# A change to a kernel

A Trainium2 kernel in raw Bass. Each change is traced through the code before it is run; then its result is given, and at the end why.

## The inputs

The reference program's inputs, by name, type and shape:

~~~text
L0_attn_a_x: float32 [2, 1024, 128]
L0_attn_a_time_maa_x: float32 [1, 1, 128]
L0_attn_a_time_maa_w: float32 [1, 1, 128]
L0_attn_a_time_maa_k: float32 [1, 1, 128]
L0_attn_a_time_maa_v: float32 [1, 1, 128]
L0_attn_a_time_maa_r: float32 [1, 1, 128]
L0_attn_a_maa_w1: float32 [128, 128]
L0_attn_a_maa_w2: float32 [4, 32, 128]
L0_attn_a_decay_w1: float32 [128, 64]
L0_attn_a_decay_w2: float32 [64, 128]
L0_attn_a_time_decay: float32 [1, 1, 128]
L0_attn_a_time_faaaa: float32 [1, 16, 1, 1, 8]
L0_attn_a_Wr: float32 [128, 128]
L0_attn_a_Wk: float32 [128, 128]
L0_attn_a_Wv: float32 [128, 128]
L0_attn_a_Wo: float32 [128, 128]
L0_attn_a_ln_g: float32 [128]
L0_attn_a_ln_b: float32 [128]
L0_attn_b_w_qkv: float32 [3072, 128]
L0_attn_b_w_out: float32 [128, 1024]
L0_attn_b_b_out: float32 [128]
L0_ffn_gate_w: float32 [128, 32]
L0_ffn_shared_gate_w: float32 [128, 256]
L0_ffn_shared_up_w: float32 [128, 256]
L0_ffn_shared_down_w: float32 [256, 128]
L0_ffn_routed_gate_w: float32 [32, 128, 256]
L0_ffn_routed_up_w: float32 [32, 128, 256]
L0_ffn_routed_down_w: float32 [32, 256, 128]
~~~

## The kernel

This version passes the check below. Parts that the changes do not touch are left out, as marked.

~~~python
from contextlib import ExitStack
import concourse.bass as bass
from concourse import mybir
F32 = mybir.dt.float32
BF16 = mybir.dt.bfloat16
I32 = mybir.dt.int32
U32 = mybir.dt.uint32
ALU = mybir.AluOpType
ACT = mybir.ActivationFunctionType
AX = mybir.AxisListType.X
P = 128
C = 128
BATCH = 2
SEQ = 1024
TOK = BATCH * SEQ
TILES = TOK // P
CHUNK = 512
CT = CHUNK // P
STEPS = TOK // CHUNK
HALVES = SEQ // CHUNK
EPS = 1e-5
ARENA = 23808
BACK_AT = ARENA - TOK
HEADS_A = 16
# ... lines 25 to 28 left out
D_B = 64
# ... lines 30 to 33 left out
EXPERTS = 32
INNER = 256
WROW = 2 * INNER + INNER // P * C
SLOT_ROWS = 32
SLOTS = 96
SIDE = P // SLOT_ROWS
RUNS = SLOTS * SLOT_ROWS // P
ROW = C + 1
ROUNDER = 2.0 ** 23
assert SLOTS >= TOK // SLOT_ROWS + EXPERTS - 1 and RUNS % 8 == 0
CONST = {}
# ... lines 45 to 53 left out
        self.eng, self.sem, self.n, self.moving = eng, sem, 0, 0
# ... lines 55 to 63 left out
def hybrid_block(nc, w, out):
    with ExitStack() as ctx:
# ... lines 66 to 69 left out
        psum = ctx.enter_context(nc.psum_tensor("psum", [P, 8 * 512], F32))
        bank = [psum[:, i * 512:i * 512 + 512] for i in range(8)]
        experts = sb("experts", [P, EXPERTS * WROW])
        x_tok = sb("x_tok", [P, TOK])
        const = sb("const", [P, CONST["pick"][0]])
        vectors = sb("vectors", [P, 9])
        gate_w = sb("gate_w", [P, EXPERTS])
# ... lines 77 to 79 left out
        place_col = sb("place_col", [P, 1])
# ... lines 81 to 87 left out
        arena = sb("arena", [P, ARENA])
        used = [0]
        def carve(n):
            at = used[0]
            used[0] += n
            assert used[0] <= ARENA, used[0]
            return arena[:, at:at + n]
        def constant(name):
            at, width = CONST[name]
            return const[:, at:at + width]
        ident = constant("ident")
# ... lines 99 to 101 left out
        loaded, loaded_later, loaded_turned = sem("loaded"), sem("loaded_later"), sem("loaded_turned")
        loaded_x, loaded_experts = sem("loaded_x"), sem("loaded_experts")
        ids = sem("ids")
        zero_row, zeroed, stored = sem("zero_row"), sem("zeroed"), sem("stored")
        dve_chain, act_chain, pool_chain = sem("dve_chain"), sem("act_chain"), sem("pool_chain")
        ln_var, ln_rstd = sem("ln_var"), sem("ln_rstd")
        def tiles_of(ap):
            return ap.rearrange("p (a b) -> p a b", b=C)
        def over(col):
            return col.unsqueeze(2).to_broadcast([P, CT, C])
        mean, var, rstd = (stat[:, CT * i:CT * i + CT] for i in range(3))
        def norm_first(dve, chain, src, centred, square):
# ... lines 114 to 117 left out
            dve.tensor_scalar(var, var, 1.0 / C, EPS, ALU.mult, ALU.add).then_inc(ln_var, 1)
        def norm_last(dve, centred, target, n):
            dve.wait_ge(ln_rstd, n + 1)
# ... lines 121 to 125 left out
        def norm_power(pool, n, var=var, rstd=rstd):
            pool.wait_ge(ln_var, n + 1)
            pool.tensor_tensor(rstd, var, constant("half")[:, 0:CT], ALU.pow).then_inc(ln_rstd, 1)
# ... lines 129 to 134 left out
        wrkvo = carve(4 * C)
        wv_turned, wo_turned = carve(C), carve(C)
        ln_turned = carve(2)
        a_heads, a_spread, a_rows = carve(P), carve(2 * P), carve(2 * P)
        a_decay = carve(1)
# ... lines 140 to 152 stand in the diff
            "y yt yn yn_t yn_copied o added").split()}
        XT_BANK, MISC, WIDE, YB, OB = bank[0], bank[1], bank[2:6], bank[6], bank[7]
        HALF = N_A // 2
        def after(eng, signal, count):
            if count > 0:
                eng.wait_ge(signal, count)
        def turned(columns):
            return columns.rearrange("p (h q j) -> p j q h", q=2, j=4)
        def a_pe(pe):
            def turn_x(c):
                pe.wait_ge(s["xn"], c + 1)
                pe.wait_ge(s["rows"], 1)
# ... lines 165 to 168 left out
                i.then_inc(s["xt"], 1)
# ... lines 170 to 200 left out
            def spread_rows(c, q):
# ... lines 202 to 208 left out
                for j in range(HALF):
                    rows = slice(32 * j, 32 * j + 32)
# ... lines 211 to 246 left out
            pe.matmul(MISC[:, 0:1], constant("head_ones"), t_decay, start=True, stop=True).then_inc(s["decay_in"], 1)
# ... lines 248 to 252 left out
            for c in range(-2, STEPS + 1):
# ... lines 254 to 260 left out
                    mix_out(c + 1)
                if back:
                    turn_y(c - 1)
                if now:
# ... lines 265 to 270 stand in the diff
                    decay_out(c + 1)
                if now:
# ... lines 273 to 284 stand in the diff
                    turn_x(c + 2)
                if next_:
                    project(c + 1, 2)
                if later_:
# ... lines 289 to 291 left out
        def a_act(act):
            chain = Chain(act, act_chain)
            def norm_x(c):
                act.wait_ge(s["shift"], c + 1)
                after(act, s["xt"], c)
# ... lines 297 to 299 left out
                i.then_inc(s["xn"], 1)
            def copy_x(c):
                x = a_x[c % 2]
                act.wait_ge(s["xt"], c + 1)
# ... lines 304 to 308 left out
                act.activation(x[:, 1:CHUNK + 1], XT_BANK[:, :], ACT.Copy).then_inc(s["xs"], 1)
# ... lines 310 to 313 left out
            def shift_mixed(c):
                act.wait_ge(s["wf"], c + 1)
                after(act, s["proj"], 3 * c)
                for f in (2, 3):
                    act.activation(a_t[f], WIDE[f][:, :], ACT.Identity, bias=(maa_v, maa_r)[f - 2]).then_inc(s["shifted"], 1)
# ... lines 319 to 362 left out
            act.activation(w1_before, w1, ACT.Copy, scale=maa_x).then_inc(s["mixers"], 1)
# ... lines 364 to 374 left out
            act.activation(a_decay[:, 0:1], MISC[:, 0:1], ACT.Copy, scale=1.0 / N_A).then_inc(s["decay_mean"], 1)
            act.wait_ge(s["decay_mean"], 1)
            act.wait_ge(s["rows_in"], 1)
            act.activation(a_rows, XT_BANK[:, 0:2 * P], ACT.Copy).then_inc(s["rows"], 1)
            norm_x(0)
            for c in range(-2, STEPS + 1):
# ... lines 381 to 383 left out
                    copy_y(c - 1)
                if next_:
                    shift_mixed(c + 1)
                if now:
# ... lines 388 to 399 stand in the diff
                if later_:
                    copy_x(c + 2)
                if next_:
                    projected(c + 1, 2)
                if later_:
                    mix(c + 2)
        def a_pool(pool):
            def power(which, c, seen):
                pool.wait_ge(s[("var", "var_y")[which]], seen)
                pool.tensor_tensor(a_rstd[which][c], a_stats[which][c][:, 1:2 * CT:2], constant("half")[:, 0:CT], ALU.pow)\
# ... lines 410 to 416 left out
            def mixed(c, f):
                pool.wait_ge(s["shifted"], 2 * c + f - 1)
                pool.wait_ge(s["xx"], c + 1)
                pool.tensor_tensor(a_t[f], a_t[f], a_xx, ALU.mult).then_inc(s["tv"], 1)
            def products(c):
                pool.wait_ge(s["rkv"], 3 * c + 3)
                after(pool, s["diag_in"], c)
                pool.tensor_tensor(a_ruk, a_r[c % 2], a_k[c % 2], ALU.mult).then_inc(s["ruk"], 1)
            def weigh(c, m):
                pool.wait_ge(s["state"], N_A * c + m + 1)
                after(pool, s["picked"], 2 * c + (m >= HALF))
                pool.tensor_tensor(a_g[m % HALF], a_r[c % 2], a_state[:, m, 0:CHUNK], ALU.mult).then_inc(s["g"], 1)
            def diagonal(c):
                pool.wait_ge(s["diag"], c + 1)
                pool.tensor_tensor(a_diag, a_diag, a_v[c % 2], ALU.mult).then_inc(s["dv"], 1)
# ... lines 432 to 436 left out
            difference(0)
            mixed(0, 2)
            mixed(0, 3)
            difference(1)
# ... lines 441 to 446 stand in the diff
                    weigh(c, 1)
                if next_:
                    mixed(c + 1, 2)
                    mixed(c + 1, 3)
# ... lines 451 to 463 left out
        def a_dve(dve):
            chain = Chain(dve, dve_chain)
            def statistics(which, c):
                src = x_tok[:, c * CHUNK:c * CHUNK + CHUNK] if which == 0 else XT_BANK
# ... lines 468 to 475 left out
                var = a_stats[which][c][:, 1:2 * CT:2]
                dve.tensor_scalar(var, var, EPS, None, ALU.add).then_inc(s[("var", "var_y")[which]], 1)
            def shift(which, c, seen):
                dve.wait_ge(s[("rstd", "rstd_y")[which]], seen)
                dve.scalar_tensor_tensor(a_shift[which][c], a_stats[which][c][:, 0:2 * CT:2], -1.0, a_rstd[which][c],
                                         ALU.mult, ALU.mult).then_inc(s[("shift", "shift_y")[which]], 1)
# ... lines 482 to 495 left out
            def key_value(c, m):
                if m % HALF == 0:
                    dve.wait_ge(s["rkv"], 3 * c + 2)
                    dve.wait_ge(s["rowed"], 2 * c + m // HALF + 1)
                after(dve, s["state"], N_A * c + m - HALF + 1)
                dve.tensor_tensor(a_kv[m % HALF], a_k[c % 2], WIDE[m % HALF][:, :], ALU.mult).then_inc(s["kv"], 1)
            def scan(c, m):
# ... lines 503 to 505 left out
                dve.tensor_tensor_scan(a_state[:, m, 1:CHUNK + 1], a_d[c % 2], a_kv[m % HALF], a_state[:, m, 0:1],
                                       ALU.mult, ALU.add).then_inc(s["state"], 1)
            def add_output(c):
                dve.wait_ge(s["o"], c + 1)
                chunk = x_tok[:, c * CHUNK:c * CHUNK + CHUNK]
                dve.tensor_tensor(chunk, chunk, OB[:, :], ALU.add).then_inc(s["added"], 1)
# ... lines 512 to 518 left out
            chain(dve.tensor_scalar(by_head(dw2[0:DECAY, :]),
                                    dw2_mean[0:DECAY, 0:HEADS_A].unsqueeze(2).to_broadcast([DECAY, HEADS_A, N_A]),
                                    1.0 / N_A, None, ALU.mult))
            dve.tensor_copy(dw2_mean[0:DECAY, :], dw2[0:DECAY, :]).then_inc(s["weights"], 1)
            for c in (1, 2):
                statistics(0, c)
                shift(0, c, c + 1)
            mixed(0, 0)
            mixed(0, 1)
            dve.reduce_sum(place_col[:, 0:1], constant("later"), AX).then_inc(ids, 1)
            dve.wait_ge(ids, 1)
            chain(dve.tensor_scalar(place_col[:, 0:1], place_col[:, 0:1], -1.0, -1.0, ALU.mult, ALU.add))
            chain(dve.tensor_scalar(spare[:, :], constant("slot_no")[:, 0:RUNS], float(P), float(TOK), ALU.mult, ALU.add))
# ... lines 532 to 543 stand in the diff
                if c == 1:
                    shift(0, 3, 4)
                if now:
                    scan(c, 2)
                if back:
                    statistics(1, c - 1)
                if now:
                    scan(c, 3)
# ... lines 552 to 557 stand in the diff
                    key_value(c, 6)
                    key_value(c, 7)
                    for m in range(HALF, N_A):
# ... lines 561 to 585 stand in the diff
        f_gxt = [carve(P) for _ in range(2)]
        f_sg, f_sh = ([a[:, i * INNER:i * INNER + INNER] for i in range(2)] for a in f_gated)
# ... lines 588 to 624 stand in the diff
            pe.matmul(bank[0][:, :], later_bf, f_one_hot[:, :], start=True, stop=True).then_inc(t["rank"], 1)
            def shared_in(c):
                done(pe, "h", 2 * c)
                for n in (0, 2, 1, 3):
                    pe.matmul(bank[2 + n][:, :], shared_up[:, n * P:n * P + P], f_xt[:, c * CHUNK:c * CHUNK + CHUNK],
                              start=True, stop=True).then_inc(t["shared"], 1)
            def shared_out(c):
                done(pe, "h", 2 * c + 2)
                done(pe, "down", c)
                for i in range(CT):
                    for half in range(2):
                        mm = pe.matmul(bank[6][:, i * C:i * C + C], f_h[half][:, i * P:i * P + P],
                                       shared_down[:, half * C:half * C + C], start=(half == 0), stop=(half == 1))
# ... lines 638 to 643 stand in the diff
            done(pe, "rows", 1)
            pe.wait_ge(loaded_experts, 16 * EXPERT_LOADS)
            expert_at = {}
            def find(s):
                expert_at[s] = pe.value_load(f_slot_at[0:1, SIDE * s:SIDE * s + 1], min_val=0, max_val=(EXPERTS - 1) * WROW)
# ... lines 649 to 651 left out
            def turn_in(s):
                pe.wait_ge(slot_in[s % 8], 16 * (RUNS // 8 * k + s // 8 + 1))
                pe.transpose(bank[s % 2][:, 0:P], f_gx[s % 8][:, 0:C], ident).then_inc(t["gx_t"], 1)
            def gate_up(s):
# ... lines 656 to 659 left out
                for j, weights in enumerate(side_weights(s, 0, 2 * INNER)):
                    rows = slice(SLOT_ROWS * j, SLOT_ROWS * j + SLOT_ROWS)
                    mm = pe.matmul(bank[2 + s % 2][rows, :], f_gxt[s % 2][:, rows], weights, start=True, stop=True)
                mm.then_inc(t["gu"], 1)
            def turn_h(s):
                done(pe, "sh", s + 1)
                for half in range(2):
                    part = slice(half * P, half * P + P)
                    mm = pe.transpose(bank[4 + s % 2][:, part], f_sh[s % 2][:, part], ident)
                mm.then_inc(t["sh_t"], 1)
            def down(s):
                done(pe, "sht", s + 1)
                done(pe, "y_copied", s - 1)
                for half in range(2):
                    for j, weights in enumerate(side_weights(s, 2 * INNER + half * C, C)):
                        rows = slice(half * P + SLOT_ROWS * j, half * P + SLOT_ROWS * j + SLOT_ROWS)
                        mm = pe.matmul(bank[6 + s % 2][SLOT_ROWS * j:SLOT_ROWS * j + SLOT_ROWS, 0:C], f_sht[s % 2][:, rows],
                                       weights, start=(half == 0), stop=(half == 1))
                mm.then_inc(t["y"], 1)
            for s in range(-1, RUNS + 2):
# ... lines 680 to 685 left out
                if 0 <= s - 2:
                    down(s - 2)
                if 0 <= s - 1 < RUNS:
                    turn_h(s - 1)
        def f_act(act, k):
# ... lines 691 to 701 stand in the diff
                    done(act, "h", 2 * (c - 1) + n + 1)
                    act.activation(f_gated[n], bank[2 + n][:, :], ACT.Silu).then_inc(t["gated"], 1)
            def copy_in(s):
                done(act, "gx_t", s + 1)
                done(act, "gu", s - 1)
                act.activation(f_gxt[s % 2], bank[s % 2][:, 0:P], ACT.Copy).then_inc(t["gxt"], 1)
            def gate(s):
                done(act, "gu", s + 1)
                done(act, "sh", s - 1)
                act.activation(f_sg[s % 2], bank[2 + s % 2][:, 0:INNER], ACT.Silu).then_inc(t["sg"], 1)
            def copy_y(s):
                done(act, "y", s + 1)
                after(act, returned[s % 4], 16 * (RUNS // 4 * k + s // 4))
                act.activation(f_gy[s % 4], bank[6 + s % 2][:, 0:C], ACT.Copy).then_inc(t["y_copied"], 1)
            def copy_weights(s):
                done(act, "y", s - 4)
                at = act.value_load(f_slot_at[0:1, SIDE * s + 1:SIDE * s + 2], min_val=0, max_val=(EXPERTS - 1) * WROW)
                act.activation(f_w_act[s % 5], experts[:, bass.ds(at, WROW)], ACT.Copy).then_inc(t["w_act"], 1)
            done(act, "rows", 1)
# ... lines 721 to 723 left out
            for s in range(-1, RUNS + 2):
                if s + 1 < RUNS:
                    copy_in(s + 1)
                if 0 <= s and s + 2 < RUNS:
                    copy_weights(s + 2)
                if 0 <= s < RUNS:
# ... lines 730 to 780 stand in the diff
            chain(dve.tensor_tensor_scan(f_upto, constant("tile_reset"), bank[1][:, :], 0.0, ALU.mult, ALU.add))
            chain(dve.tensor_scalar(f_tiles, by(f_upto)[:, :, TILES - 1], SLOT_ROWS / 2 - 0.5, 1.0 / SLOT_ROWS,
                                    ALU.add, ALU.mult))
            chain(dve.tensor_scalar(f_tiles, f_tiles, ROUNDER, None, ALU.add))
            chain(dve.tensor_scalar(f_tiles, f_tiles, ROUNDER, None, ALU.subtract))
            chain(dve.tensor_tensor_scan(f_upto_slot, f_ones, f_tiles, 0.0, ALU.mult, ALU.add))
            chain(dve.tensor_tensor(f_first, f_upto_slot, f_tiles, ALU.subtract))
            chain(dve.tensor_scalar(f_first, f_first, float(SLOT_ROWS), None, ALU.mult))
            done(dve, "rank", 1)
            chain(dve.tensor_tensor(f_place, f_upto, bank[0][:, :], ALU.add))
            chain(dve.tensor_tensor(by(f_place), by(f_place), spread(f_first), ALU.add))
            chain(dve.tensor_tensor(f_place, f_place, f_one_hot[:, :], ALU.mult))
            chain(dve.reduce_sum(f_place_row, f_place.rearrange("p (e i) -> p i e", e=EXPERTS), AX))
            dve.tensor_copy(f_row[:, :], f_place_row).then_inc(t["placed"], 1)
            def product_shared(c):
                done(dve, "y_shared", c)
                for n in range(2):
                    done(dve, "shared", 4 * c + 2 * n + 2)
                    done(dve, "gated", 2 * c + n + 1)
                    dve.tensor_tensor(f_h[n], f_gated[n], bank[4 + n][:, :], ALU.mult).then_inc(t["h"], 1)
            def add_shared(c):
# ... lines 802 to 814 stand in the diff
                    product_shared(c + 1)
            def product(s):
                done(dve, "sg", s + 1)
                done(dve, "sh_t", s - 1)
                dve.tensor_tensor(f_sh[s % 2], f_sg[s % 2], bank[2 + s % 2][:, INNER:2 * INNER], ALU.mult)\
                   .then_inc(t["sh"], 1)
            def copy_h(s):
                done(dve, "sh_t", s + 1)
                done(dve, "y", s - 1)
                dve.tensor_copy(f_sht[s % 2], bank[4 + s % 2][:, 0:INNER]).then_inc(t["sht"], 1)
            def copy_weights(s):
                done(dve, "y", s - 4)
                at = dve.value_load(f_slot_at[0:1, SIDE * s + 2:SIDE * s + 3], min_val=0, max_val=(EXPERTS - 1) * WROW)
                dve.tensor_copy(f_w_dve[s % 5], experts[:, bass.ds(at, WROW)]).then_inc(t["w_dve"], 1)
# ... lines 829 to 839 left out
            done(dve, "down", STEPS)
        def add_experts(dve, k, c):
            dve.wait_ge(gathered[c], 16 * (k + 1))
            part = slice(c * CHUNK, c * CHUNK + CHUNK)
            return dve.tensor_tensor(x_tok[:, part], x_tok[:, part], f_back[:, part], ALU.add)
        def f_pool(pool, k):
# ... lines 846 to 859 stand in the diff
            for i in range(TILES):
                pool.indirect_dma_start(out=sorted_x[k], out_offset=bass.IndirectOffsetOnAxis(ap=f_row[:, i:i + 1], axis=0),
                                        in_=f_xs[:, i, :], in_offset=None).then_inc(scattered, 16)
            def address(s):
                pool.wait_ge(slot_in[s % 8], 16 * (RUNS // 8 * k + s // 8 + 1))
                pool.tensor_copy(f_to[:, s:s + 1], f_gx[s % 8][:, C:ROW]).then_inc(t["to"], 1)
# ... lines 866 to 874 left out
        def f_sp(sp, k):
            def done(eng, name, count):
                if count > 0:
                    eng.wait_ge(t[name], PER[name] * k + count)
            def weights(s):
                done(sp, "y", s - 5)
                at = sp.value_load(f_slot_at[0:1, SIDE * s + 3:SIDE * s + 4], min_val=0, max_val=(EXPERTS - 1) * WROW)
                sp.dma_start(f_w[s % 6], w["experts"][:, bass.ds(at, WROW)]).then_inc(w_slot[s % 6], 16)
# ... lines 883 to 891 left out
            sp.wait_ge(scattered, 16 * TILES * (k + 1))
# ... lines 893 to 903 left out
        used[0] = 0
# ... lines 905 to 922 left out
        for level in range(1, LEVELS + 1):
            width = TOK // 2 ** level
# ... lines 925 to 941 left out
        S, Y, Z = bank[2:4], bank[4:6], bank[6:8]
# ... lines 943 to 954 left out
        def packed(level, side, dst, b):
# ... lines 956 to 961 left out
            if level < 4:
                pairs = half.rearrange("p r (g two k) -> p r g two k", two=2, k=16)
                to = dst[:, level, :, 0:64] if level == 2 else dst[:, 3, :, 0:32]
# ... lines 965 to 984 left out
        def b_pe(pe):
            def turn_x(c):
                pe.wait_ge(h["xn"], c + 1)
                after(pe, h["x"], c)
                for i in range(CT):
                    mm = pe.transpose(bank[7][:, i * P:i * P + P], b_norm[c][:, i * C:i * C + C], ident)
# ... lines 991 to 1007 left out
            def project_last(n):
                at = n // PAIRS * CHUNK + 3 * P
                bank_free("in", n, 4)
                for which, x in enumerate((b_odd, b_even)):
                    mm = pe.matmul(ring("in", n, 4)[:, which * P:which * P + P], b_w[n % 2][:, which * P:which * P + P],
                                   x[:, at:at + P], start=True, stop=True)
                mm.then_inc(h["proj"], 1)
            def values(n):
                b = n // PAIRS
                for i in range(TILES_B):
# ... lines 1018 to 1021 left out
                    mm = pe.matmul(ring("in", n, 5 + i // 4)[:, i % 4 * P:i % 4 * P + P], x, b_w[n % 2][:, 2 * P:3 * P],
# ... lines 1023 to 1025 left out
            def scores(n, part):
# ... lines 1027 to 1031 left out
                count = part.stop - part.start
                for head in range(2):
                    rows = slice(head * D_B, head * D_B + D_B)
                    mask = mask_bf[rows, rough * 64:rough * 64 + 64].unsqueeze(1).to_broadcast([D_B, count, 64])
                    pe.matmul(S[head][:, 0:64 * count], pair_bf[rows, :], mask, start=True, stop=False)
                for i in range(part.start, part.stop):
                    for r in range(2):
                        for head in range(2):
                            rows = slice(head * D_B, head * D_B + D_B)
                            at = (i - part.start) * 64
                            mm = pe.matmul(S[head][64 * r:64 * r + 64, at:at + 64], qk_block(b_q, i, r)[rows],
                                           qk_block(b_k, i, r)[rows], start=False, stop=(i == part.stop - 1))
                mm.then_inc(h["scored"], 1)
            def weighted(n, part):
# ... lines 1046 to 1051 left out
                for i in range(part.start, part.stop):
                    for head in range(2):
                        for r in range(2):
                            rows, out = slice(64 * r, 64 * r + 64), slice(64 * head, 64 * head + 64)
# ... lines 1056 to 1058 left out
                if not rough:
                    after(pe, h["z_out"], n)
                    for head in range(2):
                        for r in range(2):
                            rows, out = slice(64 * r, 64 * r + 64), slice(64 * head, 64 * head + 64)
                            mm = pe.matmul(Z[r][out], b_ones[rows], b_e[n % 2][rows, head * CHUNK:head * CHUNK + CHUNK],
                                           start=True, stop=False)
                else:
                    for i in range(part.start, part.stop):
                        for head in range(2):
                            for r in range(2):
                                rows, out = slice(64 * r, 64 * r + 64), slice(64 * head, 64 * head + 64)
                                for cols, place in places(r, i):
                                    mm = pe.matmul(place(Z[r][out]), b_ones[rows], e[rows, head, i - part.start, cols],
                                                   start=False, stop=last_place(r, i, cols))
                mm.then_inc(h["summed"], 1)
            def project_out(n):
                pe.wait_ge(h["normed"], n + 1)
                pe.wait_ge(wo_in[n % 2], 16 * (n // 2) + 16)
                for i in range(SEQ // P):
                    if i % 4 == 0:
                        bank_free("out", n, i // 4)
                    mm = pe.matmul(ring("out", n, i // 4)[:, i % 4 * C:i % 4 * C + C], b_yn[:, i * P:i * P + P],
# ... lines 1082 to 1125 left out
        def b_act(act):
# ... lines 1127 to 1142 left out
            def drain(n, j):
                act.wait_ge(h["proj"], IN * n + j + 1)
                src = ring("in", n, j)
                if j < 4:
# ... lines 1147 to 1149 left out
                    act.activation((b_q, b_k)[which][:, part * CHUNK:part * CHUNK + CHUNK], src, ACT.Copy,
                                   scale=(D_B ** -0.5, 1.0)[which]).then_inc(h["drained"], 1)
# ... lines 1152 to 1203 left out
        def b_dve(dve, chain):
            def statistics(c):
# ... lines 1206 to 1212 left out
                var = b_stats[c][:, 1:2 * CT:2]
                dve.tensor_scalar(var, var, EPS, None, ALU.add).then_inc(ln_var, 1)
            def shift(c):
# ... lines 1216 to 1218 left out
            def pool_first(c):
                dve.wait_ge(h["x"], c + 1)
                two = half_columns(b_x, c).rearrange("p i (n two) -> p i n two", two=2)
                to = b_pool[1][:, c * CHUNK // 2:(c + 1) * CHUNK // 2].rearrange("p (i n) -> p i n", i=8)
                dve.tensor_tensor(to, two[:, :, :, 0], two[:, :, :, 1], ALU.add).then_inc(h["pooled"], 1)
            def pool_rest(b):
                for level in range(2, LEVELS + 1):
                    dve.wait_ge(h["pooled"], pooled_up_to(level - 1, b))
                    two = b_pool[level - 1].rearrange("p (b n two) -> p b n two", b=2, two=2)[:, b]
                    to = b_pool[level].rearrange("p (b n) -> p b n", b=2)[:, b]
# ... lines 1229 to 1361 left out
        LOADS, LATER_LOADS, TURNED_LOADS = len(loads), len(later), len(turned_loads)
# ... lines 1363 to 1436 left out
        at, width = CONST[name]
# ... lines 1438 to 1449 left out
    put("tile_start", (P * np.arange(float(TILES)))[None])
# ... lines 1451 to 1461 left out
    col = lambda v: np.ascontiguousarray(v.reshape(C, 1))
# ... lines 1463 to 1494 left out
~~~

## The check

Each version is built for the chip and then run in the instruction-level simulator with its race detector on. The run must end, and the outputs must be finite and agree with the reference within bounds. A version can fail by a data race, a semaphore race, a deadlock, NaN or inf, wrong values, a read of memory that it has not written, or a refusal by the build. The simulator fills memory that was never written with NaN and refuses most reads of bytes that still belong to an earlier tile. The race detector takes semaphore waits and drains, with what follows from them, as order. Queue order serves between TensorE's matmuls and transposes, except in the row-tile case below; on another engine it does not order a compute instruction's write after an earlier compute instruction's read, whatever the distance. It also counts as data races, when nothing orders them, two engines on one PSUM bank and 32-partition quadrant, reads included; two matmuls from different row tiles of one tiling mode into one bank and quadrant; and two Pool instructions in which different Q7 cores both read or both write the same 16 partitions, the cores being counted from each operand's start partition. A wait on an engine's compute instruction covers its earlier compute instructions. Most reads of SBUF or PSUM bytes last written under another tensor's name are refused, padding included.

## Change 1, to the kernel above

~~~diff
--- before.py
+++ after.py
@@ -140,13 +140,16 @@
         a_bn, a_stats = carve(CT * 6), [[carve(2 * CT) for _ in range(STEPS)] for _ in range(2)]
         a_rstd, a_shift = ([[carve(CT) for _ in range(STEPS)] for _ in range(2)] for _ in range(2))
         a_xn, a_yn = carve(CHUNK), carve(CHUNK)
+        F_ROWS_AT, F_SMALL_AT = used[0], ARENA - 400
         a_x = [carve(CHUNK + 1) for _ in range(2)]
         a_xx, a_mix, a_th = carve(CHUNK), carve(CHUNK), carve(CHUNK)
         a_t = [carve(CHUNK) for _ in range(4)]
+        F_ROWS_END = used[0]
         a_d, a_k, a_v, a_r = ([carve(CHUNK) for _ in range(2)] for _ in range(4))
         a_kv, a_g = [carve(CHUNK) for _ in range(4)], [carve(CHUNK) for _ in range(4)]
         a_state = carve(N_A * (CHUNK + 1)).rearrange("p (m t) -> p m t", m=N_A)
         a_ruk, a_diag, a_y, a_ynt = (carve(CHUNK) for _ in range(4))
+        assert used[0] <= F_SMALL_AT, used[0]
         s = {n: sem("a_" + n) for n in (
             "heads weights mixers spread rows_in rows decay_in decay_mean var rstd shift var_y rstd_y shift_y xn xt xs xx "
             "mix_in mix wf tw shifted tv hidden th dlog d proj rkv rowed kv state g picked ruk diag_in diag dv dvacc "
@@ -265,6 +268,8 @@
                     diagonal(c)
                 if next_:
                     decay_hidden(c + 1)
+                if c == STEPS:
+                    front_turn(pe, 0, 1)
                 if now:
                     spread_rows(c, 1)
                 if next_:
@@ -273,12 +278,19 @@
                     pick(c, 0)
                 if back:
                     turn_back(c - 1)
+                if c == STEPS - 1:
+                    front_turn(pe, 0, 0)
+                if c == STEPS:
+                    front_logits(pe, 0, 1)
                 if next_:
                     project(c + 1, 0)
                 if back:
                     if c == 1:
                         pe.wait_ge(loaded_turned, TURNED_LOADS * 16)
                     project_y(c - 1)
+                if c == STEPS - 1:
+                    pe.wait_ge(loaded_later, LATER_LOADS * 16)
+                    front_logits(pe, 0, 0)
                 if next_:
                     project(c + 1, 1)
                 if later_:
@@ -388,12 +400,19 @@
                     copy_diagonal(c)
                 if later_ and c + 2 > 0:
                     norm_x(c + 2)
+                if c == STEPS - 1:
+                    front_norm(act, 0, 0)
+                if c == STEPS:
+                    front_copy(act, 0, 1)
                 if next_:
                     hidden(c + 1)
                     decay(c + 1)
                 if back:
                     norm_y(c - 1)
                     copy_back(c - 1)
+                if c == STEPS - 1:
+                    front_norm(act, 0, 1)
+                    front_copy(act, 0, 0)
                 if next_:
                     projected(c + 1, 0)
                     projected(c + 1, 1)
@@ -441,6 +460,11 @@
             for c in range(STEPS + 1):
                 now, next_, later_ = c < STEPS, c + 1 < STEPS, c + 2 < STEPS
                 back = 1 <= c
+                if c == STEPS - 1:
+                    front_power(pool, 0, 0)
+                    front_power(pool, 0, 1)
+                if c == STEPS:
+                    front_power(pool, 0, 2)
                 if now:
                     products(c)
                     weigh(c, 0)
@@ -532,12 +556,23 @@
             dve.tensor_scalar(spare[:, :], spare[:, :], place_col[:, 0:1], None, ALU.add).then_inc(ids, 1)
             for c in range(STEPS + 1):
                 now, next_, back = c < STEPS, c + 1 < STEPS, 1 <= c
+                if c == STEPS - 1:
+                    front_statistics(dve, chain, 0)
+                    front_statistics(dve, chain, 1)
+                if c == STEPS:
+                    route(dve, chain, 0, 0)
                 if now:
                     first_states(c, 0)
                     for m in range(HALF):
                         key_value(c, m)
+                    if c == STEPS - 1:
+                        dve.wait_ge(s["rkv"], 3 * STEPS)
+                        row_ids(dve)
                     scan(c, 0)
                     scan(c, 1)
+                if c == STEPS - 1:
+                    front_shift(dve, 0, 0)
+                    front_shift(dve, 0, 1)
                 if next_:
                     mixed(c + 1, 0)
                     mixed(c + 1, 1)
@@ -552,6 +587,9 @@
                     first_states(c, 1)
                     key_value(c, 4)
                     key_value(c, 5)
+                if c == STEPS:
+                    front_shift(dve, 0, 2)
+                    route(dve, chain, 0, 1)
                 if back:
                     shift(1, c - 1, c)
                 if now:
@@ -561,25 +599,24 @@
                         scan(c, m)
                 if back:
                     add_output(c - 1)
+                if c == STEPS - 1:
+                    front_statistics(dve, chain, 2)
                 if c == 0:
                     statistics(0, 3)
             dve.wait_ge(s["added"], STEPS)
             return chain
         used[0] = 0
-        f_xs = carve(TILES * ROW).rearrange("p (i c) -> p i c", c=ROW)
-        f_square = carve(CHUNK)
-        f_xt = carve(TOK)
         f_gated = [carve(CHUNK) for _ in range(2)]
         f_h = [carve(CHUNK) for _ in range(2)]
+        f_upto, f_place = (carve(EXPERTS * TILES) for _ in range(2))
+        f_tiles, f_first, f_upto_slot, f_ones, f_slot_cmp = (carve(EXPERTS) for _ in range(5))
+        f_slot_col, f_slot_row, f_place_row = carve(1), carve(SLOTS), carve(TILES)
+        assert used[0] <= F_ROWS_AT, used[0]
+        used[0] = F_ROWS_AT
+        f_xs = carve(TILES * ROW).rearrange("p (i c) -> p i c", c=ROW)
+        f_xt = carve(TOK)
+        assert used[0] <= F_ROWS_END, used[0]
         f_one_hot = sb("one_hot", [P, EXPERTS * TILES], BF16)
-        f_mean, f_var, f_rstd = (carve(TILES) for _ in range(3))
-        f_best = carve(TILES)
-        f_score = carve(TILES)
-        f_pick = [carve(CT * EXPERTS) for _ in range(2)]
-        f_rank = carve(CT)
-        f_upto, f_place = (carve(EXPERTS * TILES) for _ in range(2))
-        f_tiles, f_first, f_upto_slot, f_ones = (carve(EXPERTS) for _ in range(4))
-        f_slot_row, f_place_row = carve(SLOTS), carve(TILES)
         f_slot_at, f_row = sb("slot_at", [P, SLOTS], I32), sb("row", [P, TILES], U32)
         f_to = sb("to", [P, RUNS], U32)
         f_gx = [carve(ROW) for _ in range(8)]
@@ -588,37 +625,110 @@
         f_sht = [f_h[0][:, i * INNER:i * INNER + INNER] for i in range(2)]
         f_gy = [carve(C) for _ in range(4)]
         f_w = [carve(WROW) for _ in range(6)]
-        f_slot_cmp = arena[:, used[0]:used[0] + SLOTS * EXPERTS]
         f_w_act, f_w_dve = ([carve(WROW) for _ in range(5)] for _ in range(2))
+        assert used[0] <= F_SMALL_AT, used[0]
+        used[0] = F_SMALL_AT
+        f_bn, f_stats = carve(CT * 6), [carve(2 * CT) for _ in range(STEPS)]
+        f_rstd, f_shift = ([carve(CT) for _ in range(STEPS)] for _ in range(2))
+        f_best, f_score, f_rank = carve(TILES), carve(TILES), carve(CT)
+        f_pick = [carve(CT * EXPERTS) for _ in range(2)]
         f_back = arena[:, BACK_AT:ARENA]
         LN_F, LN_B = [0, 2 * STEPS], STEPS
-        signals = ("ids xn xt xt_copied logits best scored scaled counts rank placed rows shared gated h y_shared down "
+        signals = ("ids shift xn xt xt_copied logits best scored scaled counts rank placed slot_col slot_row rows shared gated h y_shared down "
                    "gx_t gxt gu sg sh sh_t sht y y_copied to w_act w_dve").split()
         t = {n: sem("f_" + n) for n in signals}
         PER = {n: RUNS for n in signals}
-        PER.update({n: STEPS for n in "xn xt xt_copied logits best y_shared down".split()})
-        PER.update({n: 1 for n in "ids scored scaled counts rank placed rows".split()})
+        PER.update({n: STEPS for n in "shift xn xt xt_copied logits best scored scaled y_shared down".split()})
+        PER.update({n: 1 for n in "ids counts rank placed slot_col slot_row rows".split()})
         PER.update(shared=4 * STEPS, gated=2 * STEPS, h=2 * STEPS)
         gathered = [sem(f"f_gathered{c}") for c in range(STEPS)]
         scattered, returned = sem("f_scattered"), [sem(f"f_returned{j}") for j in range(4)]
         slot_in, w_slot = [sem(f"f_slot_in{j}") for j in range(8)], [sem(f"f_w_slot{j}") for j in range(6)]
+        def front_done(eng, k, name, count):
+            if count > 0:
+                eng.wait_ge(t[name], PER[name] * k + count)
+        def front_bank(c):
+            return bank[1 + c % 2]
+        def part_of(col, c, width=CT):
+            return col[:, c * width:c * width + width]
+        def front_statistics(dve, chain, c):
+            for i in range(CT):
+                ins = dve.bn_stats(f_bn[:, 6 * i:6 * i + 6], x_tok[:, c * CHUNK + i * C:c * CHUNK + i * C + C])
+            chain(ins)
+            for i in range(CT):
+                ins = dve.bn_aggr(f_stats[c][:, 2 * i:2 * i + 2], f_bn[:, 6 * i:6 * i + 6])
+            chain(ins)
+            var = f_stats[c][:, 1:2 * CT:2]
+            dve.tensor_scalar(var, var, EPS, None, ALU.add).then_inc(ln_var, 1)
+        def front_power(pool, k, c):
+            norm_power(pool, c + LN_F[k], f_stats[c][:, 1:2 * CT:2], f_rstd[c])
+        def front_shift(dve, k, c):
+            dve.wait_ge(ln_rstd, LN_F[k] + c + 1)
+            dve.scalar_tensor_tensor(f_shift[c], f_stats[c][:, 0:2 * CT:2], -1.0, f_rstd[c], ALU.mult, ALU.mult)\
+               .then_inc(t["shift"], 1)
+        def front_norm(act, k, c):
+            front_done(act, k, "shift", c + 1)
+            for i in range(CT):
+                ins = act.activation(f_xs[:, c * CT + i, 0:C], x_tok[:, c * CHUNK + i * C:c * CHUNK + i * C + C],
+                                     ACT.Identity, scale=f_rstd[c][:, i:i + 1], bias=f_shift[c][:, i:i + 1])
+            ins.then_inc(t["xn"], 1)
+        def front_turn(pe, k, c):
+            front_done(pe, k, "xn", c + 1)
+            front_done(pe, k, "best", c - 1)
+            for i in range(CT):
+                mm = pe.transpose(front_bank(c)[:, i * P:i * P + P], f_xs[:, c * CT + i, 0:C], ident)
+            mm.then_inc(t["xt"], 1)
+        def front_copy(act, k, c):
+            front_done(act, k, "xt", c + 1)
+            act.activation(f_xt[:, c * CHUNK:c * CHUNK + CHUNK], front_bank(c)[:, :], ACT.Copy).then_inc(t["xt_copied"], 1)
+        def front_logits(pe, k, c):
+            front_done(pe, k, "xt_copied", c + 1)
+            for i in range(CT):
+                mm = pe.matmul(front_bank(c)[:, i * EXPERTS:i * EXPERTS + EXPERTS],
+                               f_xt[:, c * CHUNK + i * P:c * CHUNK + i * P + P], gate_w[:, :], start=True, stop=True)
+            mm.then_inc(t["logits"], 1)
+        def route(dve, chain, k, c):
+            front_done(dve, k, "logits", c + 1)
+            logit = front_bank(c)[:, 0:CT * EXPERTS].rearrange("p (i e) -> p i e", e=EXPERTS)
+            best = part_of(f_best, c)
+            wide = lambda a: a.unsqueeze(2).to_broadcast([P, CT, EXPERTS])
+            is_best, key = (a.rearrange("p (i e) -> p i e", e=EXPERTS) for a in f_pick)
+            falling = constant("expert_rank").unsqueeze(1).to_broadcast([P, CT, EXPERTS])
+            chain(dve.reduce_max(best, logit, AX))
+            chain(dve.tensor_tensor(is_best, logit, wide(best), ALU.is_ge))
+            chain(dve.tensor_tensor(key, is_best, falling, ALU.mult))
+            chain(dve.reduce_max(f_rank, key, AX))
+            dve.tensor_tensor(
+                f_one_hot[:, :].rearrange("p (e i) -> p i e", e=EXPERTS)[:, c * CT:c * CT + CT, :],
+                falling, wide(f_rank), ALU.is_equal).then_inc(t["best"], 1)
+            front_done(dve, k, "best", c + 1)
+        def front_score(act, k, c):
+            front_done(act, k, "best", c + 1)
+            act.activation(part_of(f_score, c), part_of(f_best, c), ACT.Sigmoid).then_inc(t["scored"], 1)
+        def front_scale(pool, k, c):
+            front_done(pool, k, "xt", c + 1)
+            front_done(pool, k, "scored", c + 1)
+            rows = f_xs[:, c * CT:c * CT + CT, 0:C]
+            pool.tensor_tensor(rows, rows, part_of(f_score, c).unsqueeze(2).to_broadcast([P, CT, C]), ALU.mult)\
+                .then_inc(t["scaled"], 1)
+        def row_ids(dve):
+            dve.tensor_scalar(f_xs[:, :, C], constant("tile_start"), place_col[:, 0:1], None, ALU.add).then_inc(t["ids"], 1)
         def f_pe(pe, k):
             def done(eng, name, count):
                 if count > 0:
                     eng.wait_ge(t[name], PER[name] * k + count)
-            pe.wait_ge(loaded_later, LATER_LOADS * 16)
-            for c in range(STEPS):
-                done(pe, "xn", c + 1)
-                done(pe, "xt_copied", c)
-                for i in range(CT):
-                    mm = pe.transpose(bank[0][:, i * P:i * P + P], f_xs[:, c * CT + i, 0:C], ident)
-                mm.then_inc(t["xt"], 1)
-                done(pe, "xt_copied", c + 1)
-                done(pe, "best", c)
-                for i in range(CT):
-                    mm = pe.matmul(bank[1][:, i * EXPERTS:i * EXPERTS + EXPERTS],
-                                   f_xt[:, c * CHUNK + i * P:c * CHUNK + i * P + P], gate_w[:, :], start=True, stop=True)
-                mm.then_inc(t["logits"], 1)
+            if k == 0:
+                front_turn(pe, k, 2)
+                front_logits(pe, k, 2)
+            else:
+                front_turn(pe, k, 0)
+                front_turn(pe, k, 1)
+                front_logits(pe, k, 0)
+                front_logits(pe, k, 1)
+                front_turn(pe, k, 2)
+                front_logits(pe, k, 2)
+            front_turn(pe, k, 3)
+            front_logits(pe, k, 3)
             done(pe, "best", STEPS)
             pe.wait_ge(zero_row, 2)
             pe.matmul(bank[1][:, :], ones_bf, f_one_hot[:, :], start=True, stop=True).then_inc(t["counts"], 1)
@@ -638,6 +748,9 @@
                 mm.then_inc(t["y_shared"], 1)
             for c in range(STEPS):
                 shared_in(c)
+                if c == 0:
+                    done(pe, "slot_col", 1)
+                    pe.matmul(bank[7][0:1, 0:P], f_slot_col, ident, start=True, stop=True).then_inc(t["slot_row"], 1)
                 shared_out(c)
             done(pe, "placed", 1)
             done(pe, "down", STEPS)
@@ -691,11 +804,25 @@
             def done(eng, name, count):
                 if count > 0:
                     eng.wait_ge(t[name], PER[name] * k + count)
-            for c in range(STEPS):
-                done(act, "xt", c + 1)
-                act.activation(f_xt[:, c * CHUNK:c * CHUNK + CHUNK], bank[0][:, :], ACT.Copy).then_inc(t["xt_copied"], 1)
-            done(act, "best", STEPS)
-            act.activation(f_score, f_best, ACT.Sigmoid).then_inc(t["scored"], 1)
+            if k == 0:
+                front_norm(act, k, 2)
+                front_copy(act, k, 2)
+                front_score(act, k, 0)
+                front_score(act, k, 1)
+                front_norm(act, k, 3)
+            else:
+                front_norm(act, k, 0)
+                front_norm(act, k, 1)
+                front_copy(act, k, 0)
+                front_norm(act, k, 2)
+                front_copy(act, k, 1)
+                front_norm(act, k, 3)
+                front_score(act, k, 0)
+                front_copy(act, k, 2)
+                front_score(act, k, 1)
+            front_copy(act, k, 3)
+            front_score(act, k, 2)
+            front_score(act, k, 3)
             for c in range(STEPS):
                 for n in range(2):
                     done(act, "shared", 4 * c + 2 * n + 1)
@@ -730,51 +857,29 @@
                     gate(s)
                 if 0 <= s - 2:
                     copy_y(s - 2)
-        def part_of(col, c, width=CT):
-            return col[:, c * width:c * width + width]
         def f_dve(dve, chain, k):
             def done(eng, name, count):
                 if count > 0:
                     eng.wait_ge(t[name], PER[name] * k + count)
-            dve.tensor_scalar(f_xs[:, :, C], constant("tile_start"), place_col[:, 0:1], None, ALU.add).then_inc(t["ids"], 1)
+            if k == 0:
+                front_statistics(dve, chain, 3)
+                route(dve, chain, k, 2)
+                front_shift(dve, k, 3)
+            else:
+                front_statistics(dve, chain, 0)
+                front_statistics(dve, chain, 1)
+                front_shift(dve, k, 0)
+                front_statistics(dve, chain, 2)
+                front_shift(dve, k, 1)
+                row_ids(dve)
+                front_statistics(dve, chain, 3)
+                front_shift(dve, k, 2)
+                route(dve, chain, k, 0)
+                front_shift(dve, k, 3)
+                route(dve, chain, k, 1)
+                route(dve, chain, k, 2)
             chain(dve.memset(f_ones, 1.0))
-            def over_tiles(col, c):
-                return part_of(col, c).unsqueeze(2).to_broadcast([P, CT, C])
-            def norm_start(c):
-                src = tiles_of(x_tok[:, c * CHUNK:c * CHUNK + CHUNK])
-                to = f_xs[:, c * CT:c * CT + CT, 0:C]
-                chain(dve.reduce_sum(part_of(f_mean, c), src, AX))
-                chain(dve.scalar_tensor_tensor(to, over_tiles(f_mean, c), -1.0 / C, src, ALU.mult, ALU.add))
-                chain(dve.tensor_tensor(tiles_of(f_square), to, to, ALU.mult))
-                chain(dve.reduce_sum(part_of(f_var, c), tiles_of(f_square), AX))
-                dve.tensor_scalar(part_of(f_var, c), part_of(f_var, c), 1.0 / C, EPS, ALU.mult, ALU.add).then_inc(ln_var, 1)
-            def norm_end(c):
-                to = f_xs[:, c * CT:c * CT + CT, 0:C]
-                dve.wait_ge(ln_rstd, LN_F[k] + c + 1)
-                dve.tensor_tensor(to, to, over_tiles(f_rstd, c), ALU.mult).then_inc(t["xn"], 1)
-            def route(c):
-                done(dve, "logits", c + 1)
-                logit = bank[1][:, 0:CT * EXPERTS].rearrange("p (i e) -> p i e", e=EXPERTS)
-                best = part_of(f_best, c)
-                wide = lambda a: a.unsqueeze(2).to_broadcast([P, CT, EXPERTS])
-                is_best, key = (a.rearrange("p (i e) -> p i e", e=EXPERTS) for a in f_pick)
-                falling = constant("expert_rank").unsqueeze(1).to_broadcast([P, CT, EXPERTS])
-                chain(dve.reduce_max(best, logit, AX))
-                chain(dve.tensor_tensor(is_best, logit, wide(best), ALU.is_ge))
-                chain(dve.tensor_tensor(key, is_best, falling, ALU.mult))
-                chain(dve.reduce_max(f_rank, key, AX))
-                dve.tensor_tensor(
-                    f_one_hot[:, :].rearrange("p (e i) -> p i e", e=EXPERTS)[:, c * CT:c * CT + CT, :],
-                    falling, wide(f_rank), ALU.is_equal).then_inc(t["best"], 1)
-                done(dve, "best", c + 1)
-            for c in range(STEPS + 1):
-                if c < STEPS:
-                    norm_start(c)
-                if c >= 1:
-                    norm_end(c - 1)
-                if c >= 2:
-                    route(c - 2)
-            route(STEPS - 1)
+            route(dve, chain, k, 3)
             by = lambda a: a.rearrange("p (e i) -> p e i", e=EXPERTS)
             spread = lambda a: a.unsqueeze(2).to_broadcast([P, EXPERTS, TILES])
             done(dve, "counts", 1)
@@ -802,13 +907,13 @@
                 chunk = x_tok[:, c * CHUNK:c * CHUNK + CHUNK]
                 done(dve, "y_shared", c + 1)
                 dve.tensor_tensor(chunk, chunk, bank[6][:, :], ALU.add).then_inc(t["down"], 1)
+            chain(dve.tensor_scalar(f_slot_cmp, f_upto_slot, place_col[:, 0:1], None, ALU.is_le))
+            chain(dve.reduce_sum(f_slot_col, f_slot_cmp, AX))
+            dve.tensor_scalar(f_slot_col, f_slot_col, EXPERTS - 1.0, None, ALU.min).then_inc(t["slot_col"], 1)
             product_shared(0)
-            by_slot = f_slot_cmp.rearrange("p (s e) -> p s e", e=EXPERTS)
-            chain(dve.tensor_tensor(by_slot, f_upto_slot.unsqueeze(1).to_broadcast([P, SLOTS, EXPERTS]),
-                                    constant("slot_no").unsqueeze(2).to_broadcast([P, SLOTS, EXPERTS]), ALU.is_le))
-            chain(dve.reduce_sum(f_slot_row, by_slot, AX))
-            chain(dve.tensor_scalar(f_slot_row, f_slot_row, EXPERTS - 1.0, float(WROW), ALU.min, ALU.mult))
-            dve.tensor_copy(f_slot_at[:, :], f_slot_row).then_inc(t["rows"], 1)
+            done(dve, "slot_row", 1)
+            chain(dve.tensor_scalar(f_slot_row[0:1, :], bank[7][0:1, 0:SLOTS], float(WROW), None, ALU.mult))
+            dve.tensor_copy(f_slot_at[0:1, :], f_slot_row[0:1, :]).then_inc(t["rows"], 1)
             for c in range(STEPS):
                 add_shared(c)
                 if c + 1 < STEPS:
@@ -846,14 +951,18 @@
             def done(eng, name, count):
                 if count > 0:
                     eng.wait_ge(t[name], PER[name] * k + count)
-            for c in range(STEPS):
-                norm_power(pool, c + LN_F[k], part_of(f_var, c), part_of(f_rstd, c))
-            done(pool, "xt", STEPS)
-            done(pool, "scored", 1)
-            rows = f_xs[:, :, 0:C]
-            pool.tensor_tensor(rows, rows, f_score.unsqueeze(2).to_broadcast([P, TILES, C]), ALU.mult)\
-                .then_inc(t["scaled"], 1)
-            done(pool, "scaled", 1)
+            if k == 0:
+                front_scale(pool, k, 0)
+                front_scale(pool, k, 1)
+                front_power(pool, k, 3)
+            else:
+                for c in range(STEPS):
+                    front_power(pool, k, c)
+                front_scale(pool, k, 0)
+                front_scale(pool, k, 1)
+            front_scale(pool, k, 2)
+            front_scale(pool, k, 3)
+            done(pool, "scaled", STEPS)
             done(pool, "ids", 1)
             done(pool, "placed", 1)
             pool.wait_ge(zeroed, 64)
~~~

### Trace

1. Hunks in order.
- Arena, phase A: `F_ROWS_AT`, `F_ROWS_END`, `F_SMALL_AT = ARENA - 400` and one assert.
- PE loop: `front_turn` and `front_logits` for chunks 0 and 1 at c = 3 and c = 4, on banks 1 and 2.
- ACT loop: `front_norm`, `front_copy` for chunks 0 and 1, writing `f_xs` and `f_xt`.
- Pool loop: `front_power` 0 and 1 at c = 3, 2 at c = 4.
- DVE loop: `front_statistics` 0, 1, 2, `front_shift` 0, 1, 2, `route` 0 and 1, `row_ids`.
- Arena, phase F: three regions, a new `f_slot_col`, a small block at `F_SMALL_AT`.
- Signals: `shift`, `slot_col`, `slot_row` added; `scored` and `scaled` become per chunk.
- Helpers `front_*`, `route`, `row_ids`; the bodies of `f_pe`, `f_act`, `f_dve`, `f_pool` reordered for k = 0 and k = 1.
- Slot table: a column sum on DVE, turned by a matmul into `bank[7][0:1, 0:P]`, scaled into row 0 of `f_slot_at`.

2. Arena sums, in fp32 words. The rows region holds a_x 1026, a_xx/a_mix/a_th 1536 and a_t 2048, in all 4610. `f_xs` is 16 * 129 = 2064 and `f_xt` 2048, in all 4112, which fits. The small block is 24 + 32 + 32 + 16 + 16 + 4 + 256 = 380, under 400. The low block is 1024 + 1024 + 1024 + 160 + 1 + 96 + 16 = 3345. The printed carves before `F_ROWS_AT` give 1411 + 24 + 64 + 64 + 1024 = 2587. The assert therefore needs 758 more words from lines 129 to 134, which are left out. `w1`, `w1_before`, `dw2`, `dw2_mean` have no printed allocation, so carves there are possible; this stays open.

3. Does the early write of `f_xs` and `f_xt` hit live phase A data? Chunk 0 of `f_xs` covers words 0 to 515, a_x[0] and three words of a_x[1]. ACT issues `front_norm(act, 0, 0)` at c = 3, after `projected(3, 2)` at c = 2, whose `rkv` count reaches 12. That evacuates PE's last `project(3, 2)`, and a wait on a PE instruction covers earlier PE reads. `mixed(3, f)` and `difference(3)` feed those projections. `row_ids` waits `dve.wait_ge(s["rkv"], 3 * STEPS)`, 12, before it writes column C. The printed order closes this, as far as the omitted bodies allow.

4. Semaphore counts of the early norm. At c = 3 DVE's `front_statistics` 0 and 1 raise `ln_var` to 1 and 2; Pool waits 1 and 2 with `LN_F[0] = 0` and raises `ln_rstd`; DVE's `front_shift` waits 1 and 2; ACT waits `shift` 1 and 2. Chunk 2 is counted third at the end of c = 3, and Pool takes it at the start of c = 4; chunk 3 follows in `f_dve`. Phase F with k = 0 thus uses counts 1 to 4, in order. No cycle: DVE's statistics wait on no later Pool work.

5. Which x_tok bytes do the statistics read, and who wrote them last? `add_output(c)` ends with
`dve.tensor_tensor(chunk, chunk, OB[:, :], ALU.add).then_inc(s["added"], 1)`.
The loop calls `add_output(c - 1)`: chunk 0 at c = 1, chunk 1 at c = 2, chunk 2 at c = 3, chunk 3 at c = 4. Chunk 0 at c = 3 was written two trips back, with waits since, such as those on `kv` and `state` work of trip 2.
For chunk 1, `add_output(1)` ends trip 2 and `front_statistics(0)` opens trip 3. Its `chain(ins)` waits on a DVE instruction issued after `add_output(1)`, which covers it. So `front_statistics(1)` reads chunk 1 safely.

6. Is chunk 2 the same? At c = 3 the lines are
`add_output(c - 1)` then `if c == STEPS - 1: front_statistics(dve, chain, 2)`.
The first instruction of the latter is `dve.bn_stats(f_bn[:, 0:6], x_tok[:, 2 * CHUNK + 0:2 * CHUNK + C])`. The write covers x_tok columns 1024 to 1535 and the read columns 1024 to 1151. Between them the printed code holds neither a wait on `added` reaching 3 nor a chain wait; the first `chain(ins)` follows all four bn_stats reads. The Trainium skill's page on VectorE says the DRAIN does not make a same-engine read after write safe, and that a semaphore is needed, or an intervening op or strict ordering on silicon. All the bn_stats here belong to the reader, and the first follows the write directly.

7. Could `add_output` end with its own wait in omitted lines 512 to 518? The kernel ends the loop with `dve.wait_ge(s["added"], STEPS)`, whose only incrementer is DVE itself. That wait would be idle had each `add_output` waited. It guards the old first read of x_tok in `f_dve`, and now `front_statistics(3)`. It stands one trip too late for chunk 2. Before the change, the loop's nearest follower, `statistics(0, 3)` at c = 0, read a chunk not yet written and had no call before it, so none was needed. The gap is new.

8. PSUM banks. `front_turn(pe, 0, 0)` writes bank 1 (`MISC`) at c = 3 after `turn_back(2)`, while `copy_back(2)` follows `front_norm(0, 0)` on ACT. Where `turn_back` writes is in left-out lines, so a conflict cannot be settled. `front_turn(0, 1)` takes bank 2 at c = 4, when `spread_rows`, `key_value` and `project` no longer run. `front_turn(c)` waits `best` c - 1, so chunk 2 waits for `route(0)`, which closes reuse.

9. Remaining places. `route` has chain waits after each producer and a final wait on `best`. `front_scale` waits both `xt` and `scored` for its chunk, closing PE's read of `f_xs`; with `scaled` at STEPS per k, `done(pool, "scaled", STEPS)` matches four increments. The slot matmul has K = 128, M = 1, N = 128: `f_slot_col` as stationary and `ident` as moving give one row of 128, legal, in bank 7, partition 0. `slot_col` is waited by PE after `shared_in(0)`; DVE raises it before `product_shared(0)`, and `slot_row` is read after that, with no cycle. Row 0 of `f_slot_at` is all that the `value_load` calls read. With k = 1, the `h` and `shared` counts keep their order.

10. Weighing. The unordered pair on x_tok chunk 2, `add_output(2)` against the bn_stats of `front_statistics(2)`, is met on every schedule in phase A at c = 3. The arena assert and the bank 1 use rest on unseen lines and rank behind it. Forecast: the race detector reports a same-engine read after write on x_tok.

Verdict before the run: it fails with a data race (chance of passing: 13 in 100).

### Result

The version failed with a data race.

~~~text
RaceCondition: Single-core race (core 0)
READ(x_tok) without proper synchronization with prior op WRITE(x_tok) which is DVE instruction #182, but this READ is only synchronized with DVE instructions through #177.
Prior Instruction I-9903 : DVE TensorTensor wait:S[a_o]>=3 out=[dt.float32@x_tok_set+1024:[[2048, 128], [1, 512]]] in=[dt.float32@x_tok_set+1024:[[2048, 128], [1, 512]], dt.float32@psum_set+3584:[[4096, 128], [1, 512]]] op=AluOpType.add  update:S[a_added]++1
Current Instruction I-9904 : DVE BNStats out=[dt.float32@arena_set+23408:[[23808, 128], [1, 6]]] in=[dt.float32@x_tok_set+1024:[[2048, 128], [1, 128]]] 
~~~

## Trying a fix

Step 6: I-9903 is `add_output(2)`, #182; I-9904 is the first `bn_stats` of `front_statistics(dve, chain, 2)`, ordered through #177. It needs `added` at 3. Likely hidden: `route(0, 1)` awaits logits behind `turn_back(3)`, which likely needs DVE's later `shift(1, 3, 4)`: a deadlock.

~~~diff
--- before.py
+++ after.py
@@ -588,9 +588,9 @@
                     key_value(c, 4)
                     key_value(c, 5)
+                if back:
+                    shift(1, c - 1, c)
                 if c == STEPS:
                     front_shift(dve, 0, 2)
                     route(dve, chain, 0, 1)
-                if back:
-                    shift(1, c - 1, c)
                 if now:
                     key_value(c, 6)
@@ -601,4 +601,5 @@
                     add_output(c - 1)
                 if c == STEPS - 1:
+                    dve.wait_ge(s["added"], c)
                     front_statistics(dve, chain, 2)
                 if c == 0:
~~~

At c = 3 three `add_output` calls have raised `added` to 3, so the wait is met and covers the write. With `shift(1, 3, 4)` ahead of `route`, the Scalar engine can norm y, the TensorEngine can pass `turn_back(3)` and reach `front_logits(pe, 0, 1)`. No space or count changes. Unseen lines leave risk: bank 1 at c = 3, and the start of `f_dve` with k = 1, whose first x_tok read lost the chained memset before it. A pass is more likely than not. Chance of passing: 66 in 100.

The patched version passed the check.

The run confirms that the patched version meets the check; it was not run on a chip. The wait for 3 is ordered after the third add and cures the reported fault. Moving `shift(1, c - 1, c)` rests on the left-out bodies of `turn_back` and `norm_y`; no run tested either hunk alone, so the deadlock is not proven.

## Why change 1 failed

The deciding rule is that queue order does not make a VectorE read after a write on the same engine safe, while a semaphore wait does; it comes from the check and from the Trainium skill's page on VectorE. Before the change, x_tok was read for this norm only after `dve.wait_ge(s["added"], STEPS)`.

Whether a chip would return stale values is unclear. The page forbids relying on the DRAIN, but its measured case of a tile just written is the tail of that tile, while here the adjacent read takes the head, and the tail is read by the fourth bn_stats with three intervening ones. The failing version was not run on a chip.

The trace in hindsight. The forecast was right, and step 6 decided it. Step 7 rightly placed the only printed wait on `added` after the loop.

The trace missed a likely second fault, a deadlock at c = 4 that the race report came before. Step 4's "No cycle" looks only at DVE's statistics and Pool, not at `route(dve, chain, 0, 1)`, which stood before `shift(1, c - 1, c)`, nor at `front_logits(pe, 0, 1)`, which PE issues after `turn_back(c - 1)`. Whether the cycle closes rests on left-out bodies. The patched version puts the shift first, which would open it; its pass shows that this order ends, not that the earlier one would hang.

The sums of 4112, 380, 3345, 2587 and 758 words recount correctly. Steps 2, 3 and 8 rested partly on left-out lines. The versions were built and run, so the arena asserts hold. The patched version keeps the early `f_xs` writes and `front_turn(pe, 0, 0)` on bank 1, and the simulator finds no race there. Step 5's closure by `chain` rests on a class body left out; the pass reports no race for chunks 0 and 1.

To carry over. When work from a later phase is moved into an earlier loop, check that each moved read is still ordered after the last writer of its bytes by a semaphore wait or a drain, even on the same VectorE queue. A wait on a later compute instruction of the writing engine serves too, as in step 5; a wait left at the loop's end no longer covers the read.
